# A change to a kernel

A Trainium2 kernel in raw Bass. Each change is traced through the code before it is run; then its result is given, and at the end why.

## The inputs

From the reference program:

~~~python
kernel_name = 'mk_perceiver_d1_seqx_r2_88ca54'
~~~

The reference program's inputs, by name, type and shape:

~~~text
x: float32 [8, 64, 512]
ctx_1024: float32 [8, 512, 512]
L0_xattn_w_cq: float32 [512]
L0_xattn_b_cq: float32 []
L0_xattn_w_c: float32 [512]
L0_xattn_b_c: float32 []
L0_xattn_w_q: float32 [512]
L0_xattn_b_q: float32 []
L0_xattn_W_l: float32 [512, 2048]
L0_xattn_b_l: float32 [512]
L0_attn_Wqkv_w: float32 [1536, 512]
L0_attn_Wqkv_b: float32 [1536]
L0_attn_conv_w: float32 [512, 512, 3]
L0_attn_conv_b: float32 [512]
L0_attn_out_w: float32 [512, 512]
L0_attn_out_b: float32 [512]
L0_ffn_gate_w: float32 [14, 512]
L0_ffn_w1: float32 [14, 512, 1024]
L0_ffn_b1: float32 [14, 1024]
L0_ffn_w2: float32 [14, 1024, 512]
L0_ffn_b2: float32 [14, 512]
~~~

## The kernel

This version passes the check below. Parts that the changes do not touch are left out, as marked.

~~~python
from contextlib import ExitStack
import concourse.bass as bass
from concourse import mybir
F32 = mybir.dt.float32
F32R = mybir.dt.float32r
I32 = mybir.dt.int32
U32 = mybir.dt.uint32
BF16 = mybir.dt.bfloat16
ALU = mybir.AluOpType
ACT = mybir.ActivationFunctionType
AX = mybir.AxisListType
P = 128
B, S = 8, 64
D = 512
# ... lines 15 to 17 left out
NT = N // P
H, DH = 16, 32
HR = P // DH
E, F = 14, 1024
# ... lines 22 to 35 left out
def perceiver_kernel(nc, t, out):
    ctx = ExitStack()
    with ctx:
# ... lines 39 to 49 left out
        ones_bf = sb("ones_bf", [P, P], BF16); before_bf = sb("before_bf", [P, P], BF16)
        before = sb("before", [P, P])
# ... lines 52 to 67 left out
        cn, cn_hi = overlaid("cn", "cn_hi", [P, NT, D])
# ... lines 69 to 136 left out
        top = sb("top", [P, NT, 8]); topi = sb("topi", [P, NT, 8], U32); topf = sb("topf", [P, NT, 2])
        wsum = sb("wsum", [P, NT]); wk = sb("wk", [P, NT, 2])
        oh = sb("oh", [P, 2, NT, E]); wsel = sb("wsel", [P, NT, E])
        wtmp = sb("wtmp", [P, NT, E]); wselT = sb("wselT", [ROWS3, NT, P], F32R)
        sel = sb("sel", [P, NT, E], BF16); sel_before = sb("sel_before", [P, NT, E], BF16)
        offset = sb("offset", [P, E]); beyond = sb("beyond", [P, E]); level = sb("level", [P, MORE])
        more = sb("more", [P, E, MORE]); made = sb("made", [P, E, MORE]); far = sb("far", [P, E])
        slot = sb("slot", [P, E])
        slot_c = sb("slot_c", [P, 2, E]); key = sb("key", [P, E, MORE]); base_slot = sb("base_slot", [P, 2])
        slot_k = sb("slot_k", [P, 2, NT]); slot_i = sb("slot_i", [P, 2, NT], I32)
        rank = sb("rank", [P, 2]); rel, inb, ww = (sb(v, [P, 2, 2, NT]) for v in ("rel", "inb", "ww")); lpos = sb("lpos", [P, 2, NT]); lw = sb("lw", [P, 2, NT]); wgot = sb("wgot", [P, 2, NT])
        G = 3 * FT // 4
        CH = G // 2
        c_hi_all = c_hi[:, :, :].rearrange("p k n -> p (k n)")
        w2_hi = [[A2r[:, 6144:7168], A2r[:, 7168:8192], wqkv_lo_flat[:, 4096:5120]],
                 [c_hi_all[:, 0:1024], c_hi_all[:, 1024:2048], wqkv_lo_flat[:, 5120:6144]]]
        h_hi = [v[:, 0:G * P].rearrange("p (f n) -> p f n", f=G) for v in (A2r[:, 1024:2048], att_r[:, :])]
        h_lo = A2r[:, 3072:5120].rearrange("p (u f n) -> p u f n", u=2, f=FT)[:, :, 0:G, :]
        c_hi_flat = c_hi[:, :, :].rearrange("p k n -> p (k n)")
        c_raw_flat = c_raw[:, :, :].rearrange("p k n -> p (k n)")
        ahead = [[wqkv_lo_flat[:, 0:F], wqkv_lo_flat[:, F:2 * F], A2r[:, 0:F], A2r[:, F:2 * F]],
                 [c_hi_flat[:, 0:F], c_hi_flat[:, F:2 * F],
                  w1_lo[:, 1, 2 * F:3 * F], w1_lo[:, 1, 3 * F:4 * F]]]
        ahead_raw = [[wqkv_flat[:, 0:F], wqkv_flat[:, F:2 * F], A2[:, 0:F], A2[:, F:2 * F]],
                     [c_raw_flat[:, 0:F], c_raw_flat[:, F:2 * F],
                      w1[:, 1, 2 * F:3 * F], w1[:, 1, 3 * F:4 * F]]]
        ahead_hi = [[wqkv_lo_flat[:, (2 + k) * F:(3 + k) * F] for k in range(KT)],
                    [w1_lo[:, 0, 0:F], w1_lo[:, 0, F:2 * F], w1_hi[:, 1, 2 * F:3 * F], w1_hi[:, 1, 3 * F:4 * F]]]
        wsel3 = att_f[:, 0:NT * ROWS3].rearrange("p (t e) -> p t e", t=NT)
        spread_rows = (attT[:, :, :], att[:, :].rearrange("p (t n) -> p t n", t=NT))
        slots_c = A2[:, 4096:4096 + 2 * (NT - 1) * E].rearrange("p (c t e) -> p c t e", c=2, t=NT - 1)
        bm, bv = (A2[:, at:at + OVER * E * MORE].rearrange("p (o i) -> p o i", o=OVER) for at in (6144, 6656))
        cnt = c2q[:, 3 * P:3 * P + NT * 2 * E].rearrange("p (t e) -> p t e", t=NT)
        blk_f = sb("blk_f", [P, 2, MAX_BLOCKS]); blk_i = sb("blk_i", [P, 2, MAX_BLOCKS], I32)
        steps = sb("steps", [P, 4])
        np_f = sb("np_f", [P, 4]); np_s = sb("np_s", [P, 2]); pairs_i = sb("pairs_i", [P, 2], I32)
        b1_sb = sb("b1_sb", [P, 2, FT])
        banks = ctx.enter_context(nc.psum_tensor("banks", [P, 8, 512], F32))
        pb = [banks[:, i, :] for i in range(8)]
        Z = pb[0:4]
# ... lines 177 to 183 stand in the diff
        x_in = [sem(f"x_in{n}") for n in range(NT)]
        qkv_high, qk_low, c_low = map(sem, ("qkv_high", "qk_low", "c_low"))
        wl_high, wl_low = sem("wl_high"), sem("wl_low")
        part_high = [sem(f"part_high{q}") for q in range(4)]; part_low = [sem(f"part_low{q}") for q in range(4)]
        conv_high, conv_low, pool_low, o_low = map(sem, ("conv_high", "conv_low", "pool_low", "o_low"))
        part_taken = sem("part_taken")
        q2c_taken, small_in = sem("q2c_taken"), sem("small_in")
        first_psum, zeros_ready = sem("first_psum"), sem("zeros_ready")
        wqkv_in, conv_in, wo_in, params_in = map(sem, ("wqkv_in", "conv_in", "wo_in", "params_in"))
        ctxT_in, ctxN_in = sem("ctxT_in"), sem("ctxN_in")
        wl_in = [sem(f"wl_in{i}") for i in range(4)]
        wl_first_in = [sem(f"wl_first_in{i}") for i in range(2)]
        w1_in, w2_in, b1_in = ([sem(f"{w}_in{u}") for u in range(2)] for w in ("w1", "w2", "b1"))
        consts, pool_step = sem("consts"), sem("pool_step")
        dve_step = sem("dve_step")
        normed, var_ready, root_ready = sem("normed"), sem("var_ready"), sem("root_ready")
        cT_psum, cT_ready, cw_ready = sem("cT_psum"), sem("cT_ready"), sem("cw_ready")
        s_psum, nmax_ready, exp_done, r_psum = map(sem, ("s_psum", "nmax_ready", "exp_done", "r_psum"))
        aT_psum, aT_ready, cq_psum, c2q_ready = map(sem, ("aT_psum", "aT_ready", "cq_psum", "c2q_ready"))
        c2qT_psum, c2qT_ready, cc_ready = map(sem, ("c2qT_psum", "c2qT_ready", "cc_ready"))
        m_ready, mT_psum, msub_ready, mexp_done = map(sem, ("m_ready", "mT_psum", "msub_ready", "mexp_done"))
        mn_ready, mn_psum, batt_ready, q2c_psum = map(sem, ("mn_ready", "mn_psum", "batt_ready", "q2c_psum"))
        cqT_ready, z_psum, pads_ready = sem("cqT_ready"), sem("z_psum"), sem("pads_ready")
        v_ready, fill_taken = sem("v_ready"), sem("fill_taken")
        filled = sem("filled")
        vx_in = [sem(f"vx_in{n}") for n in range(NT)]
        half_scored, sc_psum, sub_ready, pexp_done = map(sem, ("half_scored", "sc_psum", "sub_ready", "pexp_done"))
        hrec_ready, pr_ready, pT_psum, pT_ready = map(sem, ("hrec_ready", "pr_ready", "pT_psum", "pT_ready"))
        o_psum, o_ready, out_psum, out_taken = map(sem, ("o_psum", "o_ready", "out_psum", "out_taken"))
        lg_psum, lg_taken, lexp_done = map(sem, ("lg_psum", "lg_taken", "lexp_done"))
        top_ready = sem("top_ready")
        before_ready, last_psum, last_taken = sem("before_ready"), sem("last_psum"), sem("last_taken")
        count_taken = sem("count_taken")
        lastT_psum, last_ready, slot_row_made = sem("lastT_psum"), sem("last_ready"), sem("slot_row_made")
        sel_ready, count_psum, wsel_ready, wselT_psum = map(sem, ("sel_ready", "count_psum", "wsel_ready", "wselT_psum"))
        slots_ready, blocks_ready, scattered = map(sem, ("slots_ready", "blocks_ready", "scattered"))
        zero_made, rows_zeroed = sem("zero_made"), sem("rows_zeroed")
        gather_turn, spread_ready = sem("gather_turn"), sem("spread_ready")
        ahead_in = [sem(f"ahead_in{i}") for i in range(4)]
        next_in = [sem(f"next_in{u}") for u in range(2)]
        xg_in = [sem(f"xg_in{u}") for u in range(2)]
        hi_ready, lo_ready, xT_hi = sem("hi_ready"), sem("lo_ready"), sem("xT_hi")
        xT_psum, xT_ready, h_psum, hpre_ready = map(sem, ("xT_psum", "xT_ready", "h_psum", "hpre_ready"))
        hT_psum, gelu_done, y_psum = map(sem, ("hT_psum", "gelu_done", "y_psum"))
        y_taken = sem("y_taken")
        gelu_half, h_high, h_low = sem("gelu_half"), sem("h_high"), sem("h_low")
        w2_high, w2_low = sem("w2_high"), sem("w2_low")
        y_free = [sem(f"y_free{u}") for u in range(2)]
        y_gathered = [[sem(f"y_gathered{n}_{c}") for c in range(2)] for n in range(NT)]
        half_psum, half_taken = sem("half_psum"), sem("half_taken")
        clipped, out_stored = sem("clipped"), sem("out_stored")
        final_ready, final_last = sem("final_ready"), sem("final_last")
# ... lines 236 to 243 stand in the diff
        FILLS = BEFORE + [("v", 0), ("qk", 1, 0), ("qk", 1, 2), ("qk", 1, 4), ("qk", 1, 6),
                          ("v", 1), ("v", 2), ("v", 3)] + [
                              ("conv", p, k) for p in range(2) for k in range(KT)]
        def piece(*what):
            return FILLS.index(what)
        def conv_half(i):
            return CONV_ORDER[i // 2], slice(2 * (i % 2), 2 * (i % 2) + 2), slice(
                KT * CONV_ORDER[i // 2] + 2 * (i % 2), KT * CONV_ORDER[i // 2] + 2 * (i % 2) + 2)
        def pieces(part, n):
            return parts_ahead[:, n - 1] if part == 0 and n else parts[:, part]
        def source(part, n):
            return (cT[:, :, tile(n)], c2qT, ccT, cqT)[part]
        def sixth(i):
            return slice(D * i // 2, D * (i + 1) // 2)
        def sixth_hi(i):
            return qkv_hi[i // 2][:, :, D * (i % 2) // 2:D * (i % 2 + 1) // 2]
        def wl_half(i):
            at = KT * WL_ORDER[i // 2] + KT * (i % 2) // 2
            return slice(at, at + KT // 2)
        WL_ORDER = (0, 3, 1, 2)
        def pair_count(eng):
            eng.wait_ge(blocks_ready, 1)
            return eng.value_load(pairs_i[0:1, 0:1], min_val=E // 2, max_val=MAX_BLOCKS // 2)
        def expert_of(eng, b):
            return eng.value_load(blk_i[0:1, 0, bass.ds(b, 1)], min_val=0, max_val=E - 1)
        def rows_of(eng, b):
            return eng.value_load(blk_i[0:1, 1, bass.ds(b, 1)], min_val=0, max_val=ROW_BLOCKS - 1)
        @block.sync
        def _(sp):
            def load_x(n):
                sp.dma_start(x_res[:, n, :], t["x"][tile(n), :]).then_inc(x_in[n], 16)
            def load_ctxT(n):
                sp.wait_ge(s_psum, n)
                for j in range(2):
                    sp.dma_start(ctxT[:, j], t["ctxT"][2 * n + j]) \
                        .then_inc(ctxT_in, 16)
            def load_ctxN(n):
                if n:
                    sp.wait_ge(cq_psum, n)
                for j in range(2):
# ... lines 284 to 382 left out
        def _(act):
            act.dma_start(small[:, :], t["small"]).then_inc(small_in, 16)
            def copy_cT(l, n):
                act.wait_ge(cT_psum, NT * l + n + 1)
                nc.scalar.activation((c_hi if l == 1 else cT)[:, :, tile(n)], turn_bank(l, n)[:, :].rearrange(
                    "p (k n) -> p k n", k=KT), ACT.Copy).then_inc(cT_ready, 1)
            def widen_first():
                act.wait_ge(small_in, 16)
                act.wait_ge(cT_ready, 1)
# ... lines 392 to 397 left out
            def high_first():
                act.wait_ge(cT_psum, 1)
# ... lines 400 to 410 left out
            def high_part(part, n):
                if part == 0:
                    act.wait_ge(cT_ready, n + 1)
# ... lines 414 to 428 left out
            def turn_weights(n):
# ... lines 430 to 432 left out
                nc.scalar.activation(attT[:, :, :], TR[:, :].rearrange("p (k n) -> p k n", k=KT),
# ... lines 434 to 437 left out
            def copy_c2qT(n):
                act.wait_ge(c2qT_psum, n + 1)
                nc.scalar.activation(c2qT, TR[:, :].rearrange("p (k n) -> p k n", k=KT),
# ... lines 441 to 511 left out
            def exponentials(m):
                act.wait_ge(sub_ready, m + 1)
# ... lines 514 to 676 left out
        def _(pool):
# ... lines 678 to 693 left out
            nc.gpsimd.memset(ones_bf[:, :], 1.0).then_inc(consts, 1)
# ... lines 695 to 733 left out
            for n in range(NT):
                pool.wait_ge(slots_ready, n + 1)
                for c in range(2):
                    pool.indirect_dma_start(rows_dram, bass.IndirectOffsetOnAxis(ap=slot_i[:, c, n:n + 1], axis=0),
                                            cn[:, n, :], None).then_inc(scattered, 16)
# ... lines 739 to 761 left out
        def _(dve):
# ... lines 763 to 770 left out
            def norm_by_root(n):
                dve.wait_ge(root_ready, 2 + n)
                link(nc.vector.reciprocal(rstd[:, n:n + 1], sd[:, n:n + 1]))
                nc.vector.tensor_scalar(cn[:, n, :], x_res[:, n, :], mv[:, n, 0:1], rstd[:, n:n + 1],
                                        ALU.subtract, ALU.mult).then_inc(normed, 1)
            def norm(n):
# ... lines 777 to 787 left out
                nc.vector.tensor_scalar(cn[:, n, :], x_res[:, n, :], mv[:, n, 0:1], r,
# ... lines 789 to 803 left out
            def normalise(n):
                nc.vector.tensor_scalar(cn[:, n, :], x_res[:, n, :], mv[:, n, 0:1], rstd[:, n:n + 1],
# ... lines 806 to 810 left out
            def widen(n):
                dve.wait_ge(cT_ready, n + 1)
# ... lines 813 to 845 left out
            def norm_sums(n):
# ... lines 847 to 849 left out
                nc.vector.tensor_scalar(c2q[:, :], CQ[:, :], arec[:, n:n + 1], None, ALU.mult) \
# ... lines 851 to 876 left out
            def add_z(n):
                dve.wait_ge(z_psum, n + 1)
                link(nc.vector.tensor_tensor(x_res[:, n, :], Z[n][:, :], x_res[:, n, :], ALU.add))
                norm(n)
            def low_c(n):
                dve.wait_ge(cT_ready, NT + n + 1)
# ... lines 883 to 895 left out
            dve.wait_ge(cT_ready, 1)
# ... lines 897 to 972 left out
            def softmax(m):
# ... lines 974 to 979 left out
                nc.vector.tensor_tensor(sco[:, u], scores, hmax[:, :].unsqueeze(2).to_broadcast([P, H, S]),
                                        ALU.subtract).then_inc(sub_ready, 1)
# ... lines 982 to 987 left out
            def take_out(m):
                n = m % NT
                dve.wait_ge(o_psum, 2 * m + 2)
                for w in range(2):
# ... lines 992 to 997 left out
                    nc.vector.tensor_tensor(dst, src, bias, ALU.add).then_inc(o_ready, 1)
                if m >= NT:
                    return
                for w in range(2):
                    dve.wait_ge(o_ready, 2 * m + w + 1)
                    for hp in range(2):
                        k, b = w + 2 * hp, 2 * (n % 2)
                        at = 2 * P * w + P * hp
                        nc.vector.scalar_tensor_tensor(
                            o_lo[n // 2][:, k, b:b + 2, 1:S + 1],
                            out_bank(w)[:, at:at + P].rearrange("p (b s) -> p b s", b=2),
                            qkv_b[:, 2 * KT + k:2 * KT + k + 1],
                            o_hi[:, k, 2 * n:2 * n + 2, 1:S + 1].bitcast(F32), ALU.add, ALU.subtract).then_inc(o_low, 1)
            def low_conv(i):
                dve.wait_ge(conv_high, i + 1)
                tap, ks, tiles = conv_half(i)
                nc.vector.tensor_tensor(conv_lo[:, tiles, :], conv[:, tiles, :], conv_hi[tap][:, ks, :].bitcast(F32),
                                        ALU.subtract).then_inc(conv_low, 1)
            def add_out_bias(n):
                dve.wait_ge(normed, 2 * NT)
                link(nc.vector.tensor_tensor(x_res[:, n, :], x_res[:, n, :], ob_row[:, :], ALU.add))
            def finish(n):
                dve.wait_ge(out_psum, n + 1)
                nc.vector.tensor_tensor(x_res[:, n, :], pb[(len(FILLS) + n) % 2][:, :], x_res[:, n, :], ALU.add) \
                    .then_inc(out_taken, 1)
                dve.wait_ge(out_taken, n + 1)
            every = expert_row[:, :]
            def take_logits(n):
                dve.wait_ge(lg_psum, n + 1)
                nc.vector.tensor_copy(lgc[:, n, :], LG).then_inc(lg_taken, 1)
            def choose(n):
                dve.wait_ge(lg_taken, n + 1)
                link(nc.vector.max(top[:, n, :], lgc[:, n, :]))
                link(nc.vector.max_index(topi[:, n, :], top[:, n, :], lgc[:, n, :]))
                link(nc.vector.tensor_copy(topf[:, n, :], topi[:, n, 0:2]))
                link(nc.vector.tensor_tensor(oh[:, :, n, :], every.unsqueeze(1).to_broadcast([P, 2, E]),
                                             topf[:, n, :].unsqueeze(2).to_broadcast([P, 2, E]), ALU.is_equal))
                nc.vector.tensor_tensor(sel[:, n, :], oh[:, 0, n, :], oh[:, 1, n, :], ALU.add).then_inc(sel_ready, 1)
            def after_choice(n):
                nc.vector.tensor_scalar(lneg[:, n:n + 1], top[:, n, 0:1], -1.0, None, ALU.mult).then_inc(top_ready, 1)
                if n + 1 < NT:
                    dve.wait_ge(sel_ready, n + 1)
                    if n == 0:
                        ins = nc.vector.tensor_copy(sel_before[:, 1, :], sel[:, 0, :])
                    else:
                        ins = nc.vector.tensor_tensor(sel_before[:, n + 1, :], sel_before[:, n, :], sel[:, n, :],
                                                      ALU.add)
                    ins.then_inc(before_ready, 1)
# ... lines 1046 to 1052 stand in the diff
                                                    ALU.add, ALU.mult))
                for e in range(2):
                    nc.vector.tensor_scalar(spread_rows[e][:, n, :], slot_row[:, :], rank[:, e:e + 1], None,
                                            ALU.is_equal).then_inc(spread_ready, 1)
                dve.wait_ge(spread_ready, 2 * n + 2)
            def place(n):
                pos = cnt[:, n, 0:E]
                link(nc.vector.scalar_tensor_tensor(far[:, :], pos, float(P), beyond[:, :], ALU.is_ge, ALU.mult))
                link(nc.vector.tensor_tensor(slot[:, :], pos, offset[:, :], ALU.add))
                link(nc.vector.tensor_tensor(slot[:, :], slot[:, :], far[:, :], ALU.add))
                link(nc.vector.tensor_tensor(slot_c[:, :, :], oh[:, :, n, :],
                                             slot[:, :].unsqueeze(1).to_broadcast([P, 2, E]), ALU.mult))
                link(nc.vector.tensor_reduce(slot_k[:, :, n], slot_c[:, :, :], AX.X, ALU.add))
                nc.vector.tensor_copy(slot_i[:, :, n], slot_k[:, :, n]).then_inc(slots_ready, 1)
            def place_rest():
                rest = slice(1, NT)
                pos = cnt[:, rest, 0:E]
                a, b = (v[:, :, :].rearrange("p e q -> p (e q)").rearrange("p (t e) -> p t e", e=E)
                        for v in (made, more))
                per = (P, NT - 1, E)
                link(nc.vector.scalar_tensor_tensor(a, pos, float(P), beyond[:, :].unsqueeze(1).to_broadcast(per),
                                                    ALU.is_ge, ALU.mult))
                link(nc.vector.tensor_tensor(b, pos, offset[:, :].unsqueeze(1).to_broadcast(per), ALU.add))
                link(nc.vector.tensor_tensor(b, b, a, ALU.add))
                link(nc.vector.tensor_tensor(slots_c, oh[:, :, rest, :],
                                             b.unsqueeze(1).to_broadcast([P, 2, NT - 1, E]), ALU.mult))
                link(nc.vector.tensor_reduce(slot_k[:, :, rest], slots_c, AX.X, ALU.add))
                nc.vector.tensor_copy(slot_i[:, :, rest], slot_k[:, :, rest]).then_inc(slots_ready, NT - 1)
            def list_blocks():
                upto = cnt[:, NT - 1, E:2 * E]
                link(nc.vector.tensor_tensor(more[:, :, :], upto.unsqueeze(2).to_broadcast([P, E, MORE]),
                                             level[:, :].unsqueeze(1).to_broadcast([P, E, MORE]), ALU.is_gt))
                flat = [v[:, :, :].rearrange("p e q -> p (e q)") for v in (made, more, key)] + [over_e, over_r]
                link(nc.vector.tensor_tensor_scan(flat[0], ones[:, :], flat[1], 0.0, ALU.mult, ALU.add))
                for c in range(4):
                    link(nc.vector.tensor_scalar(np_f[:, c:c + 1], made[:, E - 1, MORE - 1:MORE], 2.0 * c, None,
                                                 ALU.is_gt))
                link(nc.vector.tensor_reduce(np_s[:, 0:1], np_f[:, :], AX.X, ALU.add))
                link(nc.vector.tensor_scalar(np_s[:, 1:2], np_s[:, 0:1], float(E // 2 - 1), None, ALU.add))
                link(nc.vector.tensor_scalar(np_s[:, 0:1], np_s[:, 0:1], float(E // 2), None, ALU.add))
                link(nc.vector.tensor_copy(pairs_i[:, :], np_s[:, :]))
# ... lines 1094 to 1164 left out
            sums(2)
            take_out(1)
            softmax(3)
            sums(3)
            for n in range(NT):
                add_out_bias(n)
            dve.wait_ge(slot_row_made, 3)
            link(nc.vector.tensor_copy(slot_row[:, :], slot_row_i))
            link(nc.vector.tensor_copy(over_e, over_e_i))
            link(nc.vector.tensor_copy(over_r, over_r_i))
            take_out(2)
            split_lo_ahead(0, range(2))
            take_out(3)
            softmax(4)
            split_lo_ahead(0, range(2, 3))
            sums(4)
            softmax(5)
            sums(5)
            take_out(4)
            softmax(6)
            split_lo_ahead(0, range(3, KT))
            sums(6)
            finish(0)
            take_out(5)
            norm(0)
            softmax(7)
            finish(1)
            take_out(6)
            sums(7)
            take_logits(0)
            variance(1)
            choose(0)
            after_choice(0)
            norm_by_root(1)
            finish(2)
            take_counts(0)
            variance(2)
            spread(0)
            take_out(7)
            take_logits(1)
# ... lines 1205 to 1219 stand in the diff
            choose(3)
            take_counts(3)
            spread(3)
            take_xT(0, 0)
            after_choice(3)
            place_rest()
            take_xT(1, 1)
            split_lo_ahead(1, range(1))
            split_lo_ahead(1, range(1, KT))
            def take_h(b, u):
                dve.wait_ge(h_psum, b + 1)
                if not isinstance(b, int) or b:
                    dve.wait_ge(hT_psum, b)
                for c in range(2):
                    nc.vector.tensor_copy(hpre[:, c * 512:(c + 1) * 512], HP[u][c][:, :]).then_inc(hpre_ready, 1)
            def routing_shares():
                dve.wait_ge(lexp_done, 2 * NT)
                link(nc.vector.reciprocal(lsum[:, :], lsum[:, :]))
                link(nc.vector.tensor_tensor(top2[:, :, :], top2[:, :, :], lsum[:, :].unsqueeze(2)
                                             .to_broadcast([P, NT, 2]), ALU.mult))
                link(nc.vector.tensor_reduce(wsum[:, :], top2[:, :, :], AX.X, ALU.add))
                link(nc.vector.tensor_scalar(wsum[:, :], wsum[:, :], 1e-10, None, ALU.max))
                link(nc.vector.reciprocal(wsum[:, :], wsum[:, :]))
                link(nc.vector.tensor_tensor(wk[:, :, :], top2[:, :, :], wsum[:, :].unsqueeze(2)
                                             .to_broadcast([P, NT, 2]), ALU.mult))
                link(nc.vector.tensor_tensor(wtmp[:, :, :], oh[:, 0], wk[:, :, 0:1].to_broadcast([P, NT, E]), ALU.mult))
                link(nc.vector.tensor_tensor(wsel[:, :, :], oh[:, 1], wk[:, :, 1:2].to_broadcast([P, NT, E]), ALU.mult))
                link(nc.vector.memset(wsel3, 0.0))
                for at in (0, 32, 64):
                    ins = nc.vector.tensor_tensor(wsel3[:, :, at:at + E], wsel[:, :, :], wtmp[:, :, :], ALU.add)
                    if at < 64:
                        link(ins)
                ins.then_inc(wsel_ready, 1)
            def low_w2(b, u):
                for i in range(CH):
                    dve.wait_ge(w2_high, CH * b + i + 1)
                    at = slice(2 * i * D, 2 * (i + 1) * D)
                    nc.vector.tensor_tensor(w2_lo[:, u, at], w2[:, u, at], w2_hi[u][i].bitcast(F32), ALU.subtract) \
                        .then_inc(w2_low, 1)
            def low_h(b, u):
# ... lines 1260 to 1309 left out
            def add_gathered(n, c):
                dve.wait_ge(y_gathered[n][c], 16)
                link(nc.vector.scalar_tensor_tensor(cn[:, n, :], got[:, n, c, :], wgot[:, c, n:n + 1],
                                                    cn[:, n, :], ALU.mult, ALU.add))
            def close(n):
                y = got[:, n, 0, :]
                dve.wait_ge(last_psum, n + 1)
                link(nc.vector.tensor_tensor(y, pb[n][:, :], cn[:, n, :], ALU.add))
# ... lines 1318 to 1328 left out
        def _(pe):
            mm = nc.tensor.matmul
            def transposes(bank, src):
                for k in range(KT):
                    ins = nc.tensor.transpose(bank[:, tile(k)], src[:, tile(k)], ident[:, :])
                return ins
            def turn_normed(l, n):
                pe.wait_ge(normed, NT * l + n + 1)
                transposes(turn_bank(l, n), cn[:, n, :]).then_inc(cT_psum, 1)
# ... lines 1338 to 1347 left out
            def project(n, part, ks=range(KT)):
                pe.wait_ge(part_high[part], n + 1)
                high, low = pieces(part, n)[:, 0], pieces(part, n)[:, 1]
                if n == 0 and part == 0:
                    pe.wait_ge(wl_low, 1)
                    for k in range(2):
                        mm(Z[0][:, :], high[:, k, :], wl_hi[:, k, :], start=(k == 0), stop=False)
                        mm(Z[0][:, :], high[:, k, :], wl_lo[:, k, :], start=False, stop=False)
                    pe.wait_ge(wl_high, 2)
                    for k in range(2, KT):
                        mm(Z[0][:, :], high[:, k, :], wl_hi[:, k, :], start=False, stop=False)
                    pe.wait_ge(wl_low, 2)
                    for k in range(2, KT):
                        mm(Z[0][:, :], high[:, k, :], wl_lo[:, k, :], start=False, stop=False)
                for k in ks if n or part else ():
# ... lines 1363 to 1365 left out
                    mm(Z[n][:, :], high[:, k, :], wl_hi[:, at, :], start=(part == 0 and k == 0), stop=False)
                    mm(Z[n][:, :], high[:, k, :], wl_lo[:, at, :], start=False, stop=False)
                pe.wait_ge(part_low[part], n + 1)
                for k in ks:
                    ins = mm(Z[n][:, :], low[:, k, :], wl_hi[:, KT * part + k, :], start=False,
# ... lines 1371 to 1382 left out
            def turn_weights(n):
# ... lines 1384 to 1386 left out
                transposes(TR, att[:, :]).then_inc(aT_psum, 1)
                pe.wait_ge(m_ready, n + 1)
                nc.tensor.transpose(MI[0:1, P:2 * P], msum[:, n:n + 1], ident[:, :]).then_inc(mT_psum, 1)
            def attend(n):
# ... lines 1391 to 1394 left out
                else:
                    pe.wait_ge(cT_ready, 2)
                for k in range(KT):
                    for j in range(2):
                        ins = mm(CQ[S * j:S * (j + 1), :], attT[:, k, S * j:S * (j + 1)], ctxN[:, j, k, :],
# ... lines 1400 to 1405 left out
            def batch_sums(n):
                pe.wait_ge(batt_ready, 2 * n + 2)
                for k in range(KT):
                    ins = mm(MI[:, Q2C + 2 * k:Q2C + 2 * k + 2], cn[:, n, tile(k)], batt[:, n, :],
                             start=True, stop=True)
                ins.then_inc(q2c_psum, 1)
            def turn_c2q(n):
                pe.wait_ge(c2q_ready, n + 1)
                transposes(TR, c2q[:, :]).then_inc(c2qT_psum, 1)
            pe.wait_ge(zeros_ready, 1)
            for _ in range(12):
                mm(Z[1][:, :], zero_bf[:, :], zero_bf[:, :].unsqueeze(1).to_broadcast([P, KT, P]), start=True, stop=True)
# ... lines 1418 to 1453 left out
            def fill_conv(slot, g, bank, parts):
# ... lines 1455 to 1457 left out
                if 0 in parts:
                    pe.wait_ge(o_ready, 4 * n + 4)
# ... lines 1460 to 1476 left out
            def fill(*slot, parts=(0, 1)):
# ... lines 1478 to 1485 left out
                if what == "qk":
                    pe.wait_ge(cT_ready, NT + 2 * n + 2)
# ... lines 1488 to 1504 left out
                        mm(bank[:, :], c_hi[:, k, tile(n)], v_hi[:, k, :], start=(k == 0), stop=False)
                        mm(bank[:, :], c_lo[:, k, tile(n)], v_hi[:, k, :], start=False, stop=False)
                    pe.wait_ge(pool_low, 2)
                    for k in range(KT):
                        ins = mm(bank[:, :], c_hi[:, k, tile(n)], wqkv_lo[:, k, 2 * D:3 * D], start=False,
                                 stop=(k == KT - 1))
                ins.then_inc(filled, 1)
            def scores(m, half):
                n = m % NT
                if half == 0:
                    if m:
                        pe.wait_ge(sub_ready, m)
                    if m >= NT:
                        last = ("conv", n // 2, KT - 1)
                    else:
                        last = BEFORE[-1] if n < 2 else ("qk", 1, 6)
                    pe.wait_ge(fill_taken, piece(*last) + 1)
                    for b in range(2):
                        mm(PS[:, b, :], ident_bf[:, :], causal_bf[:, :, :].rearrange("p h k -> p (h k)"),
                           start=True, stop=False, skip_group_check=True)
                else:
                    pe.wait_ge(half_scored, m + 1)
                for c in range(KT):
                    for b in range(2):
                        r = 2 * half + b
                        for j in range(2):
                            rows = slice(DH * r, DH * (r + 1))
                            cols = slice(n * P + S * j, n * P + S * (j + 1))
                            at = 2 * P * half + S * c
                            ins = mm(PS[S * j:S * (j + 1), b, at:at + S], qT[rows, c, cols],
                                     kT[rows, c, cols], start=False, stop=True, skip_group_check=True)
                ins.then_inc(sc_psum if half else half_scored, 1)
            def values(m):
                pe.wait_ge(pr_ready, m + 1)
                if m:
                    pe.wait_ge(pT_ready, 2 * m)
                for g in range(2 * HR):
                    ins = nc.tensor.transpose(PT[g // 4][:, tile(g % 4)],
                                              prb[:, m % 2, 2 * g:2 * g + 2, :].rearrange("p h k -> p (h k)"),
                                              ident[:, :])
                ins.then_inc(pT_psum, 1)
# ... lines 1546 to 1553 stand in the diff
                if m < NT:
                    pe.wait_ge(vx_in[n], 32)
                for hp in range(2):
                    for j in range(2):
                        for r in range(HR):
                            for w in range(2):
                                h = HR * (2 * hp + w) + r
                                v = vN if w == j else vX
                                at = 2 * P * w + P * hp + S * j
                                ins = mm(out_bank(w)[DH * r:DH * (r + 1), at:at + S],
                                         v[S * w:S * (w + 1), n, DH * h:DH * (h + 1)],
                                         prT[S * w:S * (w + 1), u, 4 * (r % 2) + 2 * (r // 2) + hp, S * j:S * (j + 1)],
                                         start=True, stop=True)
                ins.then_inc(o_psum, 2)
            def out_project(n, half):
                g = len(FILLS) + n
                if half == 0:
                    if n >= 2:
                        pe.wait_ge(out_taken, n - 1)
                    else:
                        pe.wait_ge(fill_taken, g - 1)
                    pe.wait_ge(o_ready, 2 * (NT + n) + 2)
                    if n == 0:
                        pe.wait_ge(wo_in, 16)
                for k in range(half * KT // 2, (half + 1) * KT // 2):
                    ins = mm(FB[g % 2][:, :], cT[:, k, tile(n)], wo[:, k, :], start=(k == 0), stop=(k == KT - 1))
                if half:
                    ins.then_inc(out_psum, 1)
            def turn_gate(n):
# ... lines 1583 to 1590 stand in the diff
                if n:
                    pe.wait_ge(lg_taken, n)
                for k in range(KT):
                    ins = mm(LG, cT[:, k, tile(n)], gate[:, k, :], start=(k == 0), stop=(k == KT - 1))
                ins.then_inc(lg_psum, 1)
            def counts(n):
                pe.wait_ge(sel_ready, n + 1)
                pe.wait_ge(sub_ready, 2 * NT)
                if n:
                    pe.wait_ge(before_ready, n)
                    pe.wait_ge(count_taken, n)
                for i, own in enumerate((before_bf, ones_bf)):
                    at = i * E
                    if n:
                        mm(CNT[:, at:at + E], ones_bf[:, :], sel_before[:, n, :], start=True, stop=False)
                    ins = mm(CNT[:, at:at + E], own[:, :], sel[:, n, :], start=(n == 0), stop=True)
                ins.then_inc(count_psum, 1)
            fill(*BEFORE[0])
            project(NT - 1, 1)
            project(NT - 1, 3)
            turn_normed(1, NT - 2)
            project(NT - 1, 2).then_inc(z_psum, 1)
            fill(*BEFORE[1])
            fill(*BEFORE[2])
            fill(*BEFORE[3])
            turn_normed(1, NT - 1)
            fill("v", 0)
            scores(0, 0)
            fill("qk", 1, 0)
            scores(0, 1)
            fill("qk", 1, 2)
            scores(1, 0)
            fill("qk", 1, 4)
            scores(1, 1)
            fill("qk", 1, 6)
            values(0)
            fill("v", 1)
            outputs(0)
            scores(2, 0)
            fill("v", 2)
            scores(2, 1)
            values(1)
            fill("v", 3)
            outputs(1)
            scores(3, 0)
            scores(3, 1)
            fill("conv", 0, 0)
            values(2)
            fill("conv", 0, 1)
            outputs(2)
            fill("conv", 0, 2)
            values(3)
            fill("conv", 0, 3)
            outputs(3)
            def dispatch(n, e):
                pe.wait_ge(spread_ready, 2 * n + e + 1)
                if n == 0 and e == 0:
                    pe.wait_ge(pT_ready, 4 * NT)
                    for i in range(2):
                        mm(XF[i][:, :], zero_bf[:, :], causal_bf[:, :, :].rearrange("p h k -> p (h k)"),
                           start=True, stop=False, skip_group_check=True)
                for k in range(KT):
                    ins = mm(XF[e][:, tile(k)], cn[:, n, tile(k)], spread_rows[e][:, n, :],
                             start=False, stop=(n == NT - 1), skip_group_check=True)
                if n == NT - 1:
                    ins.then_inc(xT_psum, 1)
            scores(4, 0)
            fill("conv", 1, 0, parts=(0,))
            scores(4, 1)
            fill("conv", 1, 0, parts=(1,))
            fill("conv", 1, 1)
            scores(5, 0)
            fill("conv", 1, 2)
            scores(5, 1)
            values(4)
            fill("conv", 1, 3)
            outputs(4)
            scores(6, 0)
            scores(6, 1)
            values(5)
            out_project(0, 0)
            out_project(0, 1)
            outputs(5)
            scores(7, 0)
            out_project(1, 0)
            scores(7, 1)
            values(6)
            turn_gate(0)
            out_project(1, 1)
            outputs(6)
            gate_logits(0)
            out_project(2, 0)
            out_project(2, 1)
            values(7)
            turn_gate(1)
            counts(0)
            outputs(7)
            gate_logits(1)
            out_project(3, 0)
            out_project(3, 1)
            turn_gate(2)
# ... lines 1692 to 1707 stand in the diff
                pe.wait_ge(xT_ready, b)
                transposes(XT, xg[:, u, :]).then_inc(xT_psum, 1)
            def hidden(b, u, order=range(KT), done=0):
                pe.wait_ge(xT_ready, b + 1)
                if not isinstance(b, int) or b >= 2:
                    pe.wait_ge(hpre_ready, 2 * b - 2)
                first = isinstance(b, int) and b < 2
                for i, k in enumerate(order):
                    i += done
                    pe.wait_ge(lo_ready, KT * b + i + 1)
                    part = slice(k * F, (k + 1) * F)
                    high = ahead_hi[b][k] if first else w1_hi[:, u, part]
                    low = ahead[b][k] if first else w1_lo[:, u, part]
                    for c in range(2):
                        at = slice(c * 512, (c + 1) * 512)
                        mm(HP[u][c][:, :], xr[:, 0, u, k, :], high[:, at], start=(i == 0), stop=False)
                        mm(HP[u][c][:, :], xr[:, 0, u, k, :], low[:, at], start=False, stop=False)
                        ins = mm(HP[u][c][:, :], xr[:, 1, u, k, :], high[:, at], start=False,
                                 stop=(i == KT - 1))
                if done + len(order) == KT:
                    ins.then_inc(h_psum, 1)
                return ins
            def turn_hidden(b):
                pe.wait_ge(hpre_ready, 2 * b + 2)
                if not isinstance(b, int) or b:
                    pe.wait_ge(gelu_done, b)
                for f in range(FT):
                    ins = nc.tensor.transpose(HT[f // 4][:, tile(f % 4)], hpre[:, tile(f)], ident[:, :])
                ins.then_inc(hT_psum, 1)
            def output(b, u, loaded, between=None):
                pe.wait_ge(gelu_done, b + 1)
                pe.wait_ge(w2_in[u], loaded)
                if not isinstance(b, int) or b:
                    pe.wait_ge(y_taken, b + 1)
                if isinstance(b, int):
                    for f in range(FT):
                        if between and f == FT // 2:
                            between()
                        ins = mm(YP[:, :], hT[:, u, f, :], w2[:, u, f * D:(f + 1) * D],
                                 start=(f == 0), stop=(f == FT - 1))
# ... lines 1748 to 1750 left out
            def split_output(onto, b, u, at, width, between=None):
# ... lines 1752 to 1756 left out
                for f in range(G):
# ... lines 1758 to 1760 left out
                    own = slice(f % 2 * D + at, f % 2 * D + at + width)
                    mm(onto, h_hi[u][:, f, :], w2_hi[u][f // 2][:, own], start=False, stop=False)
                    mm(onto, h_hi[u][:, f, :], w2_lo[:, u, cols], start=False, stop=False)
                    ins = mm(onto, h_lo[:, u, f, :], w2_hi[u][f // 2][:, own], start=False, stop=(f == G - 1))
# ... lines 1765 to 1781 left out
            pe.wait_ge(count_taken, NT)
# ... lines 1783 to 1816 left out
            for n in range(NT):
                mm(pb[n][:, :], wselT[:, n, :], b2_r[:, :], start=True, stop=False, skip_group_check=True)
# ... lines 1819 to 1829 left out
            for n in range(NT):
                mm(pb[n][:, :], last_wT[:, 0, n, :], ysb[:, 0, :], start=False, stop=False, skip_group_check=True)
                for c in range(2):
# ... lines 1833 to 1835 left out
                    ins = mm(pb[n][:, half], last_wT[:, 1, n, :], ysb[:, 1, half], start=False, stop=True,
# ... lines 1837 to 1876 left out
~~~

## The check

Each version is built for the chip and then run in the instruction-level simulator with its race detector on. The run must end, and the outputs must be finite and agree with the reference within bounds. A version can fail by a data race, a semaphore race, a deadlock, NaN or inf, wrong values, a read of memory that it has not written, or a refusal by the build. The simulator fills memory that was never written with NaN and refuses most reads of bytes that still belong to an earlier tile.

## Change 1, to the kernel above

~~~diff
--- before.py
+++ after.py
@@ -177,7 +177,7 @@
         SC, TR, CQ, MI = pb[4:8]
         FB, PT, TB, PS, PO = pb[0:2], pb[2:4], pb[4], banks[:, 5:7, :], pb[7]
         LG = pb[6][:, 0:E]
-        CNT = pb[5]
+        CNT = pb[6][:, 32:32 + 2 * E]
         HALF = (pb[4][:, 0:D // 2], pb[5][:, 0:D // 2])
         HP, HT, XT, YP = (pb[0:2], pb[2:4]), pb[4:6], pb[6], pb[7]
         XF = pb[2:4]
@@ -236,8 +236,10 @@
         block = ctx.enter_context(nc.Block())
         def tile(n):
             return slice(n * P, (n + 1) * P)
+        def gate_bank(n):
+            return pb[5] if n else TB
         def turn_bank(l, n):
-            return TB if l == 2 else Z[n] if l == 1 or n >= 2 else (TR, CQ)[n]
+            return gate_bank(n) if l == 2 else Z[n] if l == 1 or n >= 2 else (TR, CQ)[n]
         def out_bank(w):
             return TB if w else PO
         BEFORE = [("qk", 0, f) for f in range(0, 2 * KT, 2)]
@@ -1046,7 +1048,7 @@
                     dve.wait_ge(before_ready, n + 1)
             def take_counts(n):
                 dve.wait_ge(count_psum, n + 1)
-                nc.vector.tensor_copy(cnt[:, n, :], CNT[:, 0:2 * E]).then_inc(count_taken, 1)
+                nc.vector.tensor_copy(cnt[:, n, :], CNT).then_inc(count_taken, 1)
                 dve.wait_ge(count_taken, n + 1)
             def spread(n):
                 link(nc.vector.scalar_tensor_tensor(rank[:, :], cnt[:, n, 0:2], 1.0, sel[:, n, 0:2],
@@ -1205,15 +1207,15 @@
             choose(1)
             norm_by_root(2)
             after_choice(1)
+            place(0)
             finish(3)
             variance(3)
             take_counts(1)
+            spread(1)
             norm_by_root(3)
-            place(0)
             take_logits(2)
             choose(2)
             after_choice(2)
-            spread(1)
             take_counts(2)
             spread(2)
             take_logits(3)
@@ -1546,8 +1548,8 @@
             def outputs(m):
                 n, u = m % NT, m % 2
                 pe.wait_ge(pT_ready, 2 * m + 2)
-                if m >= 2 * NT - 2:
-                    pe.wait_ge(cT_ready, m + 3)
+                if m == 2 * NT - 2:
+                    pe.wait_ge(cT_ready, 2 * NT + 1)
                 if m:
                     pe.wait_ge(o_ready, 2 * m)
                     pe.wait_ge(o_low, 4 * min(m, NT))
@@ -1583,8 +1585,10 @@
                 pe.wait_ge(normed, 2 * NT + n + 1)
                 if n:
                     pe.wait_ge(cT_ready, 2 * NT + n)
-                pe.wait_ge(o_ready, 2 * (NT + min(n + 2, NT)))
-                transposes(TB, cn[:, n, :]).then_inc(cT_psum, 1)
+                    pe.wait_ge(sub_ready, 2 * NT)
+                else:
+                    pe.wait_ge(o_ready, 2 * (NT + 2))
+                transposes(gate_bank(n), cn[:, n, :]).then_inc(cT_psum, 1)
             def gate_logits(n):
                 pe.wait_ge(cT_ready, 2 * NT + n + 1)
                 pe.wait_ge(sub_ready, 2 * NT)
@@ -1692,16 +1696,16 @@
             counts(1)
             dispatch(0, 0)
             gate_logits(2)
+            dispatch(0, 1)
             turn_gate(3)
-            dispatch(0, 1)
             counts(2)
+            dispatch(1, 0)
             gate_logits(3)
-            dispatch(1, 0)
             dispatch(1, 1)
+            dispatch(2, 0)
             counts(3)
-            dispatch(2, 0)
+            dispatch(2, 1)
             dispatch(3, 0)
-            dispatch(2, 1)
             dispatch(3, 1)
             def turn_x(b, u, loaded):
                 pe.wait_ge(xg_in[u], loaded)
~~~

### Trace

1. Hunks in order.
 - CNT moves from bank 5 to bank 6, columns 32:60. LG stays at bank 6, columns 0:14.
 - `gate_bank(n)`: TB (bank 4) for n=0, bank 5 for n≥1. `turn_bank(2, n)` follows it.
 - `take_counts` copies all of CNT (28 columns).
 - DVE order: `place(0)` goes before `finish(3)`, and `spread(1)` directly after `take_counts(1)`.
 - `outputs(m)`: the cT_ready wait remains for m=6 only, with value 9.
 - `turn_gate`: n=0 waits o_ready 12, and n≥1 waits sub_ready 8. The target is `gate_bank(n)`.
 - PE order: dispatches, counts and gate_logits are re-interleaved.

2. Shapes. `cnt` has 2*E = 28 columns, and CNT is 32:60, 28 fp32 columns inside a 512-column bank. `CNT[:, at:at+E]` with at = 0, 14 gives columns 32:46 and 46:60. LG ends at 14, so no bytes overlap. DVE may read PSUM and PE may write it. Legal.

3. Are written-bits damaged by sharing bank 6? By the PSUM page of the Trainium skill, a start matmul clears bits over the whole 2 KiB bank but keeps data. In `counts(n)` each column group is a start matmul (ones_bf × sel_before), followed at once by before_bf or ones_bf × sel with start=False. The second group starts only after the first is complete. `gate_logits` runs its four k in a row. PE matmuls keep program order, so no accumulation group is open across the other. Values stay right.

4. Bank 5 for gate transposes. The previous occupant is PS (banks 5 and 6), written by scores(7) and read by softmax(7). `turn_gate(1)` waits `sub_ready, 2 * NT` = 8, incremented by the last printed read of `scores`. `turn_gate(2)` and `turn_gate(3)` wait cT_ready 10 and 11, so the ScalarE copy of the previous tile has left bank 5. No counts live there any more. The next user is HT[1] = bank 5; `gate_logits(3)` already waited cT_ready 12 on the same PE queue. Ordered.

5. Bank 4 and the dropped waits. `turn_gate(0)` stands after values(6) and waits o_ready 12, i.e. both increments of take_out(5). `outputs(6)` writes TB after cT_ready 9, the copy of gate tile 0. `outputs(7)` lost cT_ready 10, but gate tile 1 is now in bank 5; its own wait is `o_ready, 14`, take_out(6). The old o_ready 14/16 waits of turn_gate(1..3) protected TB, which those calls no longer write.

6. Deadlock by hand.
 - DVE at take_counts(1) needs counts(1). PE reaches it after out_project(3), needing take_out(7), and turn_gate(2), needing normed 11 from norm_by_root(2). Both are earlier on DVE. counts(1) also needs sel_ready 2, before_ready 1 and count_taken 1, all earlier.
 - dispatch(0,1) needs spread_ready 2 from spread(0), earlier. turn_gate(3) needs normed 12, after take_counts(1) and spread(1), both of which can run.
 - take_logits(2) needs gate_logits(2), which needs cT_ready 11 and lg_taken 2. counts(2) then needs sel_ready 3.
 - dispatch(1,0) needs spread_ready 3 from spread(1), which precedes norm_by_root(3).
 - gate_logits(3) needs cT_ready 12 and lg_taken 3. dispatch(2,0) needs spread_ready 5, and spread(2) precedes take_logits(3). counts(3) needs choose(3), after gate_logits(3).
 No cycle in the printed lines.

7. Moved DVE work. `place(0)` reads cnt[:,0] (take_counts(0) and its wait are earlier) and oh[:, :, 0, :]. It touches neither rank nor spread_rows. No line it moved past writes offset, beyond, slot or far. `spread(1)` reads cnt[:,1] and sel[:,1], both complete. spread_ready still rises in the order 0,0,1,1,2,2,3,3. XF accumulates in banks 2 and 3, with both (3,e) last, so xT_psum keeps its meaning.

8. Does LG traffic meet CNT traffic inside bank 6? The PSUM page says any two engines on one bank × quadrant at once collide, even at disjoint columns. There are two directions.
 - PE counts(n) against DVE take_logits(n): counts waits sel_ready n+1, after lg_taken n+1. For take_logits(n+1), gate_logits(n+1) is issued after counts(n) and its increment follows it in order; counts(n+1) waits for that choice. Closed.
 - PE gate_logits(n+1) against DVE take_counts(n): `gate_logits` waits cT_ready, sub_ready 8 and lg_taken n+1. It has no count_taken wait.

9. Trip n=0. PE runs counts(0), outputs(7), gate_logits(1). DVE runs choose(0), after_choice(0), norm_by_root(1), finish(2), take_counts(0). gate_logits(1) needs cT_ready 10, which needs normed 10 from norm_by_root(1), before take_counts(0). It needs lg_taken 1, also before. outputs(7) needs o_ready 14 (take_out(6), before) and pT_ready 16. No printed wait places the read of CNT before the write of LG.

10. Trip n=1. PE runs counts(1), dispatch(0,0), gate_logits(2). dispatch(0,0) waits spread_ready 1, which implies take_counts(0) only. cT_ready 11 comes from norm_by_root(2), and lg_taken 2 precedes take_counts(1). The read is unordered with the LG write, and only four dispatch matmuls (plus two XF openers) separate them.

11. Trip n=2. PE runs counts(2), dispatch(1,0), gate_logits(3). spread_ready 3 implies take_counts(1). normed 12 and lg_taken 3 both precede take_counts(2). Unordered again. For n=3 no gate_logits follows.

12. Could the ScalarE queue supply the order? Its gate copies stand in left-out lines. The routing exponentials can depend on top_ready n+1, but after_choice(n) precedes take_counts(n) on DVE for n = 0, 1, 2, so that dependency would not help. Before the change CNT was in bank 5 and LG in bank 6, so this pair could not meet in a bank.

13. Later users of bank 6: XT in turn_x. `pe.wait_ge(count_taken, NT)` is printed, but its place relative to the first turn_x is left out.

14. Weighing. Values, deadlock and bytes close. What remains is the bank-6 pair of steps 9 to 11: a DVE read of CNT and a PE write of LG with no order between them, at disjoint columns. If the race check works per bank, the forecast is a data race first met at gate_logits(1) or gate_logits(2). If it compares only bytes or actual overlap in time, the kernel would pass, since a 28-column copy is short. The missing order makes the race somewhat more likely.

Verdict before the run: it fails with a data race (chance of passing: 45 in 100).

### Result

The version failed with a data race.

~~~text
PsumBankConflict: PSUM bank conflict (core 0): PE WRITE(banks) and the earlier DVE READ(banks) both use PSUM bank 6, partitions 0-31, and nothing orders them: the earlier instruction is DVE instruction #300 and engine PE is only synchronized with DVE instructions through #298.
Prior Instruction I-1636 : DVE TensorCopy wait:S[count_psum]>=1 out=[dt.float32@c2q_set+384:[[512, 128], [1, 28]]] in=[dt.float32@banks_set+3104:[[4096, 128], [1, 28]]]  update:S[count_taken]++1
Current Instruction I-3915 :  PE Matmult wait:S[lg_taken]>=1 out=[dt.float32@banks_set+3072:[[4096, 128], [1, 14]]] in=[dt.float32@small_set+31:[[87, 128], [1, 14]], dt.float32@cT_set+128:[[2048, 128], [1, 128]]] start_tensor_calc=True stop_tensor_calc=False tile_size=(128, 128) tile_position=(0, 0) 
~~~

## Trying a fix

Steps 8 and 9 found this pair. Column 3104 - 3072 = 32 is `CNT`, read by `take_counts(0)` as DVE #300; PE I-3915 is the first matmul of `gate_logits(1)`, synchronized through #298. Moving `CNT` caused it; steps 10 and 11 repeat it. `gate_logits` needs `count_taken`.

~~~diff
--- before.py
+++ after.py
@@ -1595,4 +1595,5 @@
                 if n:
                     pe.wait_ge(lg_taken, n)
+                    pe.wait_ge(count_taken, n)
                 for k in range(KT):
                     ins = mm(LG, cT[:, k, tile(n)], gate[:, k, :], start=(k == 0), stop=(k == KT - 1))
~~~

The wait orders `take_counts(n - 1)` before `gate_logits(n)` for n = 1, 2, 3. Each `counts(n - 1)` is already ahead on PE, and `finish(2)` and `finish(3)` need only earlier `out_project` calls, so no cycle appears. `choose(2)` needs only `gate_logits(2)`. The first `turn_x` is likely behind `xT_ready`, after `take_counts(3)`. The remaining risk is a hidden fault in the banks or the DVE order that changed. Chance of passing: 88 in 100.

The patched version passed the check.

The pass confirms that `count_taken` orders the reported pair. It does not show that the waits at n = 2 and 3 are each needed, and the patched version was not run on a chip. It cures the fault and keeps the whole change, giving up `gate_logits(n)` running ahead of `take_counts(n - 1)`. The `turn_x` remark guessed at left-out lines.

## Why change 1 failed

The rule is the one that step 8 takes from the PSUM page of the Trainium skill: two engines may not use one bank × 32-partition quadrant at the same time, even at disjoint columns. Before the change `CNT` was in bank 5 and `LG` in bank 6, so separate banks protected these lines and no wait was needed.

On a chip an overlap would raise `PSUM_COLLISION` and could corrupt the copied counts. Whether the two overlap depends on timing, not run.

The trace in hindsight. Step 9 decided it: neither `lg_taken` 1 nor `cT_ready` 10 depends on the copy in `take_counts(0)`.

One detail of step 3 is false for n=0: `counts(0)` has no `sel_before` matmul, and its single matmul per column group has `start=True`. Its conclusion stands. The semaphore values recount: `o_ready` 12 and 14, `cT_ready` 9 to 12, `spread_ready` 1, 3 and 5.

The result settles the doubt of step 14: the check works by bank and quadrant, so disjoint columns do not help. The message did not reach the pairs of steps 10 and 11. The printed waits of the failing version leave them open, and in the patched version `count_taken` 2 and 3 order them. Steps 12 and 13 touched left-out lines, and the finding did not rest on them.

To carry over. When a PSUM tile moves into a bank that another tile already uses, check every pair of engines that use the same 32-partition quadrant of that bank, in both directions, disjoint columns included. For each pair, find a wait, or a chain of waits, whose increment comes after the other engine's access, not merely near it in issue order.
